# Gated cross-attention and gated feed-forward block over sixteen batches

A Trainium2 kernel in raw Bass, and a series of changes to it. Each change is traced through the code, then its result is given.

The tensor engine issues scores ahead of time, turns their maxima to row form, recomputes the scores transposed with the maximum folded in, and multiplies the exponentials with the values, one step per batch. Vector takes the maxima, Scalar copies PSUM and computes exponentials, Pool prepares keys, queries and the attention residual, and Sync moves data through DRAM scratch. `bank_table` walks the order written in `STEP` and gives each score `s`, transposed score `t`, turn `T` and weighted product `P` a PSUM bank together with `held`, that bank's earlier occupant. `bank_free` makes the tensor engine wait until the reader of `held` is done, and counting semaphores order the other transfers. A gated feed-forward network over four chunks of tokens follows, with its first matmuls overlapping the last attention step.

## The inputs

The reference program's inputs, by name, type and shape:

~~~text
x: float32 [16, 128, 256]
ctx_2048: float32 [16, 128, 256]
g_xattn: float32 [1]
g_ffn: float32 [1]
L0_xattn_gamma: float32 []
L0_ffn_gate_w: float32 [256, 768]
L0_ffn_up_w: float32 [256, 768]
L0_ffn_down_w: float32 [768, 256]
L0_ffn_gate_scale: float32 [768]
L0_ffn_up_scale: float32 [768]
L0_ffn_down_scale: float32 [256]
~~~

## The kernel

This version passes the check below.

~~~python
import concourse.bass as bass
from concourse import mybir
from contextlib import ExitStack
NB = 16
D = 128
L = 256
NH = 8
DH = D // NH
P = 128
LT = L // P
NG = 4
PAR = 2
FILLS = LT * NG
LEAD = 14
ASIDE = 0
RING = 8
STEP = "ststststPststTstst"
ROWS = 4
SLOTW = 32
CH = 4
NCH = NB // CH
TOK = CH * P
I = 768
IT = I // P
HT = L // P
WD = 2
EPS = 1e-5
E4M3_MIN_EXP = 2.0 ** -6
E4M3_MAGIC = 1.5 * 2.0 ** 20
HALF = HT * I // 2
HALF_BINADES = (1, 2, 4, 5, 6, 8)
HALF_ROUNDED = (2, 3, 5, 6, 7, 8)
def bank_table():
    total = NB * FILLS
    order = [("s", n) for n in range(LEAD - 3)] + [("T", 0)] + [("s", n) for n in range(LEAD - 3, LEAD)]
    for b in range(NB):
        at = {"s": FILLS * b + LEAD, "t": FILLS * b, "T": b + 1, "P": b - 1}
        for kind in STEP:
            if 0 <= at[kind] < (total if kind in "st" else NB):
                order.append((kind, at[kind]))
            at[kind] += 1
    order.append(("P", NB - 1))
    last_plain = order.index(("s", total - 1))
    table, held = {}, {}
    for at, (kind, n) in enumerate(order):
        bank = at % RING
        if at > last_plain:
            bank = 2 + at % (RING - 2)
        if kind == "t" and n >= total - FILLS:
            bank = 3 + n % 3
        if kind == "P" and n >= NB - 2:
            bank = 7
        table[kind, n] = bank, held.get(bank)
        held[bank] = kind, n
    return table, held
def build(nc, x, ctx, g_xattn, g_ffn, gamma, gate_w, up_w, down_w, gate_scale, up_scale, down_scale, out):
    f32, f32r, bf16, f16, u32 = (mybir.dt.float32, mybir.dt.float32r, mybir.dt.bfloat16,
                                 mybir.dt.float16, mybir.dt.uint32)
    ALU = mybir.AluOpType
    ACT = mybir.ActivationFunctionType
    AX = mybir.AxisListType
    es = ExitStack()
    with es:
        def sb(name, shape, dt=f32):
            return es.enter_context(nc.sbuf_tensor(name, shape, dt))
        def sem(name):
            return es.enter_context(nc.semaphore(name))
        def sems(name, n):
            return [sem(f"{name}{j}") for j in range(n)]
        u_scr = nc.dram_tensor("u_scr", (NB, NH, SLOTW, L), f32, kind="Internal").ap()
        r_scr = nc.dram_tensor("r_scr", (NB, NH, L), f32, kind="Internal").ap()
        ident = sb("ident", [P, P])
        ident_b = sb("ident_b", [P, P], bf16)
        ones_b = sb("ones_b", [P, P], bf16)
        mask = sb("mask", [P, PAR])
        pick = sb("pick", [P, PAR])
        sel = sb("sel", [P, PAR, P], bf16)
        mhalf = sb("mhalf", [P, CH])
        x_sb = sb("x_sb", [P, NB, L])
        c_sb = sb("c_sb", [P, NB, L])
        km = sb("km", [P, 2, PAR, L])
        qn = sb("qn", [P, 2, L])
        qm = sb("qm", [P, 4, PAR, L])
        neg_max = sb("neg_max", [P, 2, FILLS * PAR, 2])
        nm_parts = sb("nm_parts", [P, LT, P], bf16)
        max_t = sb("max_t", [P, 2, L], bf16)
        p_t = sb("p_t", [P, 2, FILLS, PAR * L])
        v_t = sb("v_t", [P, 3, LT, NH, SLOTW])
        u_sb = sb("u_sb", [P, 2, PAR, L])
        u_n = sb("u_n", [P, 2, CH, L])
        r_n = sb("r_n", [P, 2, CH, L])
        s_sp = sb("s_sp", [P, 2, CH * NH * L // P])
        r_sp = sb("r_sp", [P, 2, CH * NH * L // P])
        r_inv = sb("r_inv", [P, 2, CH * NH * L // P])
        stats = sb("stats", [P, NB, 6])
        mv = sb("mv", [P, NB, 2])
        veps = sb("veps", [P, NB])
        rstd = sb("rstd", [P, NB])
        stats2 = sb("stats2", [P, NB, 6])
        mv2 = sb("mv2", [P, NB, 2])
        veps2 = sb("veps2", [P, NB])
        rstd2 = sb("rstd2", [P, NB])
        neg_m2 = sb("neg_m2", [P, NB])
        shift2 = sb("shift2", [P, NB])
        xn2 = sb("xn2", [P, CH, L])
        gates = sb("gates", [P, 3])
        tanhs = sb("tanhs", [P, 2])
        c_att = sb("c_att", [P, 1])
        gs = sb("gs", [P, IT])
        us = sb("us", [P, IT])
        gs_half = sb("gs_half", [P, IT])
        gus = sb("gus", [P, IT])
        ds_row = sb("ds_row", [P, L])
        w_all = sb("w_all", [P, 3, HT * I])
        w_exp = sb("w_exp", [P, 3, HT * I])
        w_gu = sb("w_gu", [P, 2, HT * I], f16)
        wg, wu = (w_gu[:, m].rearrange("p (t n) -> p t n", t=HT) for m in range(2))
        wd = sb("wd", [P, IT, L], f32r)
        f_hi = sb("f_hi", [P, IT, TOK], f32r)
        f_lo = sb("f_lo", [P, IT, TOK], f32r)
        x_t = w_exp[:].rearrange("p m n -> p (m n)")[:, 0:NCH * HT * TOK].bitcast(f16).rearrange(
            "p (c a t n) -> p c a t n", c=NCH, a=2, t=HT)
        th, ga, fu = (sb(name, [P, 2, TOK]) for name in ("th", "ga", "fu"))
        yo, o_sb = (p_t[:, 1, CH * m:CH * (m + 1), :].rearrange("p (s a) n -> p s (a n)", s=2) for m in range(2))
        ps = es.enter_context(nc.psum_tensor("ps", [P, 8, 512], f32))
        PS_T, PS_Y = 4, 6
        PS_T0 = 0
        bank_of, last_use = bank_table()
        def gate_bank(n, m):
            return (2, 6)[m] if n == 0 else (0 if n % 2 else 2) + m
        GROUPS = ((0, 1), (1, 4), (4, 8), (8, 12), (12, 16))
        def group_of(b):
            return [n for n, (lo, hi) in enumerate(GROUPS) if lo <= b < hi][0]
        x_in = sems("x_in", len(GROUPS))
        c_in = sems("c_in", len(GROUPS))
        gates_in = sem("gates_in")
        scales_in = sem("scales_in")
        w_in = sems("w_in", 3)
        consts = sem("consts")
        masks_ok = sem("masks_ok")
        sel_ok = sem("sel_ok")
        tanh_ok = sem("tanh_ok")
        coef_ok = sem("coef_ok")
        st1_ok = sem("st1_ok")
        ag1_ok = sem("ag1_ok")
        v1_ok = sem("v1_ok")
        r1_ok = sem("r1_ok")
        qn_ok = sem("qn_ok")
        qm_ok = sem("qm_ok")
        k_ok = sem("k_ok")
        s_ok = sems("s_ok", NG)
        max_ok = sem("max_ok")
        mx_hi = sem("mx_hi")
        mx_ok = sem("mx_ok")
        m_ok = sem("m_ok")
        mt_sb = sem("mt_sb")
        vt_sb = sem("vt_sb")
        st_ok = sems("st_ok", NG)
        exp_ok = sem("exp_ok")
        pv_ok = sem("pv_ok")
        u_ok = sem("u_ok")
        u_out = sems("u_out", 4)
        sum_in = sems("sum_in", 2)
        inv_ok = sem("inv_ok")
        rec_ok = sem("rec_ok")
        rec_out = sems("rec_out", 2)
        un_in = sems("un_in", 2)
        rn_in = sems("rn_in", 2)
        att_ok = sem("att_ok")
        x1_ok = sem("x1_ok")
        w_and = sem("w_and")
        w_exp_ok = sem("w_exp_ok")
        w_sum = sem("w_sum")
        w_ok = sem("w_ok")
        st2_ok = sem("st2_ok")
        ag2_ok = sem("ag2_ok")
        v2_ok = sem("v2_ok")
        r2_ok = sem("r2_ok")
        sh2_ok = sem("sh2_ok")
        n2_ok = sem("n2_ok")
        t_ok = sem("t_ok")
        hi_ok = sem("hi_ok")
        lo_ok = sem("lo_ok")
        gu_ok = sem("gu_ok")
        th_ok = sem("th_ok")
        ga_ok = sem("ga_ok")
        fu_ok = sem("fu_ok")
        fh_ok = sem("fh_ok")
        fl_ok = sem("fl_ok")
        fl_last = sem("fl_last")
        y_ok = sem("y_ok")
        yo_ok = sem("yo_ok")
        o_ok = sem("o_ok")
        last_ok = sem("last_ok")
        out_ok = sem("out_ok")
        block = es.enter_context(nc.Block())
        @block.sync
        def _(sp):
            def load(src, dst, done, n):
                lo, hi = GROUPS[n]
                sp.dma_start(dst[:, lo:hi, :], src[lo:hi].rearrange("b p l -> p b l")).then_inc(done[n], 16)
            for n in range(2):
                load(x, x_sb, x_in, n)
                load(ctx, c_sb, c_in, n)
            for j, src in enumerate((g_xattn, g_ffn, gamma)):
                sp.dma_start(gates[:, j:j + 1], src.rearrange("(a c) -> a c", c=1).broadcast_to([P, 1])
                             ).then_inc(gates_in, 16)
            for n in range(2, len(GROUPS)):
                load(x, x_sb, x_in, n)
                load(ctx, c_sb, c_in, n)
            for m, w in enumerate((gate_w, up_w, down_w)):
                src = w.rearrange("(t p) n -> p t n", p=P)
                sp.dma_start(w_all[:, m].rearrange("p (t n) -> p t n", t=src.shape[1]), src).then_inc(w_in[m], 16)
            for dst, src in ((gs, gate_scale), (us, up_scale)):
                sp.dma_start(dst[:], src.rearrange("(t p) -> p t", p=P),
                             allow_slow_non_contiguous=True).then_inc(scales_in, 16)
            sp.dma_start(ds_row[:], down_scale.rearrange("(a c) -> a c", a=1).broadcast_to([P, L])
                         ).then_inc(scales_in, 16)
            def save_u(b):
                sp.wait_ge(u_ok, b + 1)
                for e in range(PAR):
                    dst = u_scr[b].rearrange("(g e) r q -> g e r q", e=PAR)[:, e]
                    sp.dma_start(dst, u_sb[:, b % 2, e, :]
                                 ).then_inc(u_out[b % 4], 16)
            def load_sums(c):
                for b in range(CH * c, CH * (c + 1)):
                    sp.wait_ge(u_out[b % 4], 32 * (b // 4 + 1))
                if c >= 2:
                    sp.wait_ge(inv_ok, c - 1)
                sp.dma_start(s_sp[:, c % 2, :], u_scr[CH * c:CH * (c + 1), :, 0, :].rearrange("b h q -> (b h) q")
                             ).then_inc(sum_in[c % 2], 16)
            def load_heads(c):
                if c >= 2:
                    sp.wait_ge(x1_ok, c - 1)
                for j in range(CH):
                    sp.dma_start(u_n[:, c % 2, j, :], u_scr[CH * c + j, :, 1:1 + DH, :]).then_inc(un_in[c % 2], 16)
            def save_reciprocals(c):
                sp.wait_ge(rec_ok, c + 1)
                sp.dma_start(r_scr[CH * c:CH * (c + 1)].rearrange("b h q -> (b h) q"), r_sp[:, c % 2, :]
                             ).then_inc(rec_out[c % 2], 16)
            def load_reciprocals(c):
                sp.wait_ge(rec_out[c % 2], 16 * (c // 2 + 1))
                for j in range(CH):
                    src = r_scr[CH * c + j].rearrange("h (a q) -> h a q", a=1).broadcast_to([NH, DH, L])
                    sp.dma_start(r_n[:, c % 2, j, :], src).then_inc(rn_in[c % 2], 16)
            for b in range(NB):
                save_u(b)
                c, k = divmod(b, CH)
                if k == 3:
                    load_sums(c)
                    load_heads(c)
                if k == 1 and c > 0:
                    save_reciprocals(c - 1)
                    load_reciprocals(c - 1)
            save_reciprocals(NCH - 1)
            load_reciprocals(NCH - 1)
            def store(c):
                if c < NCH - 2:
                    sp.wait_ge(o_ok, c + 1)
                for q in range(CH):
                    if c >= NCH - 2:
                        sp.wait_ge(last_ok, 1 if c < NCH - 1 else 2 + q // 2)
                    sp.dma_start(out[CH * c + q], o_sb[:, c % 2, L * q:L * (q + 1)]).then_inc(out_ok, 16)
            for c in range(NCH):
                store(c)
            sp.wait_ge(out_ok, 16 * NB)
        @block.gpsimd
        def _(pool):
            nc.gpsimd.memset(ident[:], 0.0).then_inc(consts, 1)
            pool.wait_ge(consts, 1)
            nc.gpsimd.affine_select(out=ident[:], in_=ident[:], compare_op=ALU.not_equal, fill=1.0, base=0,
                                    pattern=[[-1, P]], channel_multiplier=1).then_inc(consts, 1)
            nc.gpsimd.memset(mhalf[:], -0.5).then_inc(consts, 1)
            nc.gpsimd.memset(ones_b[:], 1.0).then_inc(consts, 1)
            pool.wait_ge(consts, 4)
            nc.gpsimd.tensor_copy(ident_b[:], ident[:]).then_inc(consts, 1)
            def pow_group(n):
                lo, hi = GROUPS[n]
                pool.wait_ge(ag1_ok, hi)
                nc.gpsimd.tensor_scalar(veps[:, lo:hi], mv[:, lo:hi, 1], EPS, None, ALU.add).then_inc(v1_ok, 1)
                pool.wait_ge(v1_ok, n + 1)
                nc.gpsimd.tensor_tensor(rstd[:, lo:hi], veps[:, lo:hi], mhalf[:, 0:hi - lo], ALU.pow).then_inc(r1_ok, 1)
            def keys(b):
                pool.wait_ge(masks_ok, 1)
                pool.wait_ge(c_in[group_of(b)], 16)
                if b >= 2:
                    pool.wait_ge(max_ok, FILLS * (b - 1))
                for e in range(PAR):
                    nc.gpsimd.tensor_scalar(km[:, b % 2, e, :], c_sb[:, b, :], mask[:, e:e + 1], 1.0,
                                            ALU.mult, ALU.mult).then_inc(k_ok, 1)
            def queries(b):
                pool.wait_ge(r1_ok, group_of(b) + 1)
                if b >= 2:
                    pool.wait_ge(max_ok, FILLS * (b - 1))
                nc.gpsimd.tensor_scalar(qn[:, b % 2, :], x_sb[:, b, :], mv[:, b, 0:1], rstd[:, b:b + 1],
                                        ALU.subtract, ALU.mult).then_inc(qn_ok, 1)
                if b >= 4:
                    pool.wait_ge(exp_ok, FILLS * (b - 3))
                pool.wait_ge(qn_ok, b + 1)
                for e in range(PAR):
                    nc.gpsimd.tensor_scalar(qm[:, b % 4, e, :], qn[:, b % 2, :], mask[:, e:e + 1], 1.0,
                                            ALU.mult, ALU.mult).then_inc(qm_ok, 1)
            keys(0)
            pow_group(0)
            queries(0)
            keys(1)
            pow_group(1)
            queries(1)
            nc.gpsimd.memset(nm_parts[:], 0.0).then_inc(consts, 1)
            nc.gpsimd.memset(v_t[:].rearrange("p s t h c -> p (s t h c)"), 0.0).then_inc(consts, 1)
            pool.wait_ge(consts, 7)
            nc.gpsimd.memset(v_t[:].rearrange("p s t h c -> p (s t h) c")[:, :, 0:1], 1.0).then_inc(consts, 1)
            def rounded(k):
                m, part = k // 2, slice(HALF * (k % 2), HALF * (k % 2 + 1))
                raw, exp = w_all[:, m, part], w_exp[:, m, part]
                to = wd[:].rearrange("p t n -> p (t n)")[:, part] if m == WD else w_gu[:, m, part]
                pool.wait_ge(w_exp_ok, k + 1)
                nc.gpsimd.tensor_tensor(raw, raw, exp, ALU.add).then_inc(w_sum, 1)
                pool.wait_ge(w_sum, k + 1)
                nc.gpsimd.tensor_tensor(to, raw, exp, ALU.subtract).then_inc(w_ok, 1)
            def attention(c):
                pool.wait_ge(un_in[c % 2], 16 * CH * (c // 2 + 1))
                pool.wait_ge(rn_in[c % 2], 16 * CH * (c // 2 + 1))
                u, r = (a[:, c % 2].rearrange("p h l -> p (h l)") for a in (u_n, r_n))
                nc.gpsimd.tensor_tensor(u, u, r, ALU.mult).then_inc(att_ok, 1)
                pool.wait_ge(att_ok, c + 1)
                x1 = x_sb[:, CH * c:CH * (c + 1), :].rearrange("p h l -> p (h l)")
                nc.gpsimd.tensor_tensor(x1, u, x1, ALU.add).then_inc(x1_ok, 1)
            def rstd_chunk(c):
                pool.wait_ge(ag2_ok, CH * (c + 1))
                at = slice(CH * c, CH * (c + 1))
                nc.gpsimd.tensor_scalar(neg_m2[:, at], mv2[:, at, 0], -1.0, None, ALU.mult)
                nc.gpsimd.tensor_scalar(veps2[:, at], mv2[:, at, 1], EPS, None, ALU.add).then_inc(v2_ok, 1)
                pool.wait_ge(v2_ok, c + 1)
                nc.gpsimd.tensor_tensor(rstd2[:, at], veps2[:, at], mhalf[:], ALU.pow).then_inc(r2_ok, 1)
                pool.wait_ge(r2_ok, c + 1)
                nc.gpsimd.tensor_tensor(shift2[:, at], neg_m2[:, at], rstd2[:, at], ALU.mult).then_inc(sh2_ok, 1)
            def norm_apply_first():
                for t in range(CH):
                    q = t
                    nc.gpsimd.tensor_scalar(xn2[:, q, :], x_sb[:, t, :], mv2[:, t, 0:1], rstd2[:, t:t + 1],
                                            ALU.subtract, ALU.mult).then_inc(n2_ok, 1)
            for b in range(NB):
                if b + 2 < NB:
                    if b + 2 in (2, 4, 8, 12) and group_of(b + 2) > 1:
                        pow_group(group_of(b + 2))
                    keys(b + 2)
                    queries(b + 2)
                if b in HALF_ROUNDED:
                    rounded(HALF_ROUNDED.index(b))
                if b == 9:
                    attention(0)
                if b == 12:
                    rstd_chunk(0)
                    norm_apply_first()
                if b == 13:
                    attention(1)
            rstd_chunk(1)
            attention(2)
            def result(c):
                pool.wait_ge(yo_ok, c + 1)
                x1 = x_sb[:, CH * c:CH * (c + 1), :].rearrange("p h l -> p (h l)")
                nc.gpsimd.tensor_tensor(o_sb[:, c % 2, :], yo[:, c % 2, :], x1, ALU.add).then_inc(o_ok, 1)
            for c in range(NCH):
                for it in range(IT):
                    if c == NCH - 1 and it == IT - 1:
                        break
                    n = IT * c + it
                    pool.wait_ge(fh_ok, n + 1)
                    nc.gpsimd.tensor_tensor(f_lo[:, it, :], fu[:, it % 2, :], f_hi[:, it, :].bitcast(f32),
                                            ALU.subtract).then_inc(fl_ok, 1)
                    if c == 0 and it == 4:
                        rstd_chunk(2)
                    if c == 1 and it == 2:
                        attention(3)
                    if c == 2 and it == 0:
                        rstd_chunk(3)
                    if it == 4 and 0 < c < NCH - 1:
                        result(c - 1)
        @block.scalar
        def _(act):
            act.wait_ge(gates_in, 48)
            nc.scalar.activation(tanhs[:], gates[:, 0:2], ACT.Tanh).then_inc(tanh_ok, 1)
            def max_out(b):
                act.wait_ge(m_ok, b + 1)
                if b >= 2:
                    act.wait_ge(exp_ok, FILLS * (b - 1))
                nc.scalar.copy(max_t[:, b % 2, :], ps[:, bank_of["T", b][0], 0:L]).then_inc(mt_sb, 1)
            def v_out(b):
                act.wait_ge(consts, 8)
                if b >= 3:
                    act.wait_ge(pv_ok, b - 2)
                src = ps[:, bank_of["T", b][0], L:2 * L].rearrange("p (t h d) -> p t h d", t=LT, h=NH)
                nc.scalar.copy(v_t[:, b % 3, :, :, 1:1 + DH], src).then_inc(vt_sb, 1)
            def exps(b, i):
                n = FILLS * b + i
                act.wait_ge(st_ok[(n + ASIDE) % NG], n // NG + 1)
                if b >= 2 and i == 0:
                    act.wait_ge(pv_ok, b - 1)
                nc.scalar.activation(p_t[:, b % 2, i, :], ps[:, bank_of["t", n][0], :], ACT.Exp,
                                     scale=DH ** -0.5).then_inc(exp_ok, 1)
            def u_save(b):
                act.wait_ge(pv_ok, b + 1)
                if b >= 2:
                    act.wait_ge(u_out[(b - 2) % 4], 32 * ((b - 2) // 4 + 1))
                nc.scalar.copy(u_sb[:, b % 2].rearrange("p e q -> p (e q)"), ps[:, bank_of["P", b][0], :]).then_inc(u_ok, 1)
            def gate_tanh(n, it):
                act.wait_ge(gu_ok, n + 1)
                if n >= 2:
                    act.wait_ge(ga_ok, n - 1)
                nc.scalar.activation(th[:, it % 2, :], ps[:, gate_bank(n, 0), :], ACT.Tanh,
                                     scale=gs_half[:, it:it + 1]).then_inc(th_ok, 1)
            def fused_high(n, it):
                act.wait_ge(fu_ok, n + 1)
                nc.scalar.copy(f_hi[:, it, :], fu[:, it % 2, :]).then_inc(fh_ok, 1)
            def chunk_high(c):
                act.wait_ge(t_ok, c + 1)
                nc.scalar.copy(x_t[:, c, 0], ps[:, PS_T:PS_T + HT, :]).then_inc(hi_ok, 1)
            def norm_apply(c):
                act.wait_ge(sh2_ok, c + 1)
                act.wait_ge(t_ok, c)
                for q in range(CH):
                    t = CH * c + q
                    nc.scalar.activation(xn2[:, q, :], x_sb[:, t, :], ACT.Identity, bias=shift2[:, t:t + 1],
                                         scale=rstd2[:, t:t + 1]).then_inc(n2_ok, 1)
            max_out(0)
            v_out(0)
            for b in range(NB):
                for i in range(FILLS):
                    exps(b, i)
                    if i == 3 and b > 0:
                        u_save(b - 1)
                    if i == 5 and b + 1 < NB:
                        max_out(b + 1)
                        v_out(b + 1)
                    if i == 5 and b + 1 == NB:
                        act.wait_ge(coef_ok, 2)
                        gate_tanh(0, 0)
            for c in range(NCH):
                for it in range(IT):
                    n = IT * c + it
                    if n > 0:
                        gate_tanh(n, it)
                        fused_high(n - 1, (it - 1) % IT)
                    if n == 1:
                        u_save(NB - 1)
                    if it == 2 and c + 1 < NCH:
                        norm_apply(c + 1)
                    if it == 4 and c + 1 < NCH:
                        chunk_high(c + 1)
            fused_high(IT * NCH - 1, IT - 1)
        @block.vector
        def _(v):
            def stats_group(n):
                lo, hi = GROUPS[n]
                v.wait_ge(x_in[n], 16)
                for b in range(lo, hi):
                    nc.vector.bn_stats(stats[:, b, :], x_sb[:, b, :]).then_inc(st1_ok, 1)
                for b in range(lo, hi):
                    v.wait_ge(st1_ok, b + 1)
                    nc.vector.bn_aggr(mv[:, b, :], stats[:, b, :]).then_inc(ag1_ok, 1)
            def reduce_max(b, i):
                n = FILLS * b + i
                t, g = divmod(i, NG)
                v.wait_ge(s_ok[g], n // NG + 1)
                at = PAR * (NG * t + g)
                nc.vector.tensor_reduce(neg_max[:, b % 2, at:at + PAR, 0],
                                        ps[:, bank_of["s", n][0], :].rearrange("p (e l) -> p e l", e=PAR),
                                        axis=AX.X, op=ALU.max, negate=True).then_inc(max_ok, 1)
            def split_max(b):
                v.wait_ge(max_ok, FILLS * (b + 1))
                v.wait_ge(consts, 6)
                if b:
                    v.wait_ge(m_ok, b)
                parts = nm_parts[:].rearrange("p t (g r) -> p (t g) r", g=NG)
                high, low = (parts[:, :, r:ROWS:2] for r in range(2))
                pair = neg_max[:, b % 2].rearrange("p (m e) r -> p m e r", e=PAR)
                with nc.allow_low_precision(reason="the two bf16 parts add up to the float32 maximum"):
                    nc.vector.tensor_reduce(high, pair[:, :, :, 0:1], axis=AX.X, op=ALU.max).then_inc(mx_hi, 1)
                v.wait_ge(mx_hi, 2 * b + 1)
                nc.vector.tensor_reduce(pair[:, :, :, 1], parts[:, :, 0:ROWS].rearrange("p m (e r) -> p m e r", r=2)[:, :, :, 0:1],
                                        axis=AX.X, op=ALU.max, negate=True).then_inc(mx_hi, 1)
                v.wait_ge(mx_hi, 2 * b + 2)
                with nc.allow_low_precision(reason="the two bf16 parts add up to the float32 maximum"):
                    nc.vector.tensor_reduce(low, pair, axis=AX.X, op=ALU.add).then_inc(mx_ok, 1)
            def binades(k):
                m, part = k // 2, slice(HALF * (k % 2), HALF * (k % 2 + 1))
                raw, exp = w_all[:, m, part], w_exp[:, m, part]
                v.wait_ge(w_in[m], 16)
                nc.vector.tensor_scalar(exp.bitcast(u32), raw.bitcast(u32), 0x7F800000, None,
                                        ALU.bitwise_and).then_inc(w_and, 1)
                v.wait_ge(w_and, k + 1)
                nc.vector.tensor_scalar(exp, exp, E4M3_MIN_EXP, E4M3_MAGIC,
                                        ALU.max, ALU.mult).then_inc(w_exp_ok, 1)
            def reciprocals(c):
                v.wait_ge(sum_in[c % 2], 16 * (c // 2 + 1))
                nc.vector.reciprocal(r_inv[:, c % 2, :], s_sp[:, c % 2, :]).then_inc(inv_ok, 1)
                v.wait_ge(inv_ok, c + 1)
                if c >= 2:
                    v.wait_ge(rec_out[c % 2], 16 * (c // 2))
                nc.vector.tensor_scalar(r_sp[:, c % 2, :], r_inv[:, c % 2, :], c_att[:, 0:1], None,
                                        ALU.mult).then_inc(rec_ok, 1)
            def norm_chunk(c):
                v.wait_ge(x1_ok, c + 1)
                tiles = range(CH * c, CH * (c + 1))
                for t in tiles:
                    nc.vector.bn_stats(stats2[:, t, :], x_sb[:, t, :]).then_inc(st2_ok, 1)
                for t in tiles:
                    v.wait_ge(st2_ok, t + 1)
                    nc.vector.bn_aggr(mv2[:, t, :], stats2[:, t, :]).then_inc(ag2_ok, 1)
            def chunk_low(c, bank=PS_T):
                v.wait_ge(hi_ok, c + 1)
                nc.vector.tensor_tensor(x_t[:, c, 1], ps[:, bank:bank + HT, :], x_t[:, c, 0],
                                        ALU.subtract).then_inc(lo_ok, 1)
            v.wait_ge(consts, 4)
            nc.vector.tensor_reduce(mask[:], ident[:].rearrange("p (g e d) -> p e g d", g=NG, e=PAR),
                                    axis=AX.XY, op=ALU.add).then_inc(masks_ok, 1)
            pairs = ident[:].rearrange("p (g r) -> p g r", g=NG)
            for e in range(PAR):
                nc.vector.tensor_reduce(pick[:, e:e + 1], pairs[:, :, 2 * e:2 * e + 2], axis=AX.XY,
                                        op=ALU.add).then_inc(sel_ok, 1)
            v.wait_ge(sel_ok, 2)
            for e in range(PAR):
                nc.vector.tensor_scalar(sel[:, e, :], ones_b[:], pick[:, e:e + 1], None, ALU.mult).then_inc(sel_ok, 1)
            stats_group(0)
            stats_group(1)
            def between(b):
                if b == 0:
                    v.wait_ge(tanh_ok, 1)
                    nc.vector.tensor_tensor(c_att[:], tanhs[:, 0:1], gates[:, 2:3], ALU.mult).then_inc(coef_ok, 1)
                if b in (0, 3, 7):
                    stats_group({0: 2, 3: 3, 7: 4}[b])
                if b in HALF_BINADES:
                    binades(HALF_BINADES.index(b))
                if b in (7, 11, 15):
                    v.wait_ge(coef_ok, 1)
                    reciprocals((b - 7) // CH)
                if b == 9:
                    v.wait_ge(scales_in, 48)
                    nc.vector.tensor_scalar(ds_row[:], ds_row[:], tanhs[:, 1:2], None, ALU.mult)
                    nc.vector.tensor_scalar(gs_half[:], gs[:], 0.5, None, ALU.mult).then_inc(coef_ok, 1)
                    v.wait_ge(coef_ok, 2)
                    nc.vector.tensor_tensor(gus[:], gs_half[:], us[:], ALU.mult).then_inc(coef_ok, 1)
                if b == 12:
                    norm_chunk(0)
            for b in range(NB):
                for i in range(FILLS):
                    reduce_max(b, i)
                    if i == 0 and b > 1:
                        split_max(b - 1)
                    if i == 1 and b > 0:
                        between(b - 1)
                if b in (0, NB - 1):
                    split_max(b)
            between(NB - 1)
            v.wait_ge(t_ok, 1)
            nc.vector.tensor_copy(x_t[:, 0, 0], ps[:, PS_T0:PS_T0 + HT, :]).then_inc(hi_ok, 1)
            chunk_low(0, PS_T0)
            norm_chunk(1)
            v.wait_ge(coef_ok, 3)
            def scale_out(c):
                v.wait_ge(y_ok, c + 1)
                if c >= 2:
                    v.wait_ge(o_ok, c - 1)
                scale = ds_row[:].rearrange("p (a b l) -> p a b l", a=1, b=1).broadcast_to([P, 2, 2, L])
                nc.vector.tensor_tensor(yo[:, c % 2, :].rearrange("p (a b l) -> p a b l", a=2, b=2),
                                        ps[:, PS_Y:PS_Y + 2, :].rearrange("p a (b l) -> p a b l", b=2),
                                        scale, ALU.mult).then_inc(yo_ok, 1)
            for c in range(NCH):
                for it in range(IT):
                    n = IT * c + it
                    v.wait_ge(th_ok, n + 1)
                    nc.vector.scalar_tensor_tensor(ga[:, it % 2, :], th[:, it % 2, :], 1.0,
                                                   ps[:, gate_bank(n, 0), :], ALU.add, ALU.mult).then_inc(ga_ok, 1)
                    v.wait_ge(ga_ok, n + 1)
                    if n >= 2:
                        v.wait_ge(fl_ok, n - 1)
                    nc.vector.scalar_tensor_tensor(fu[:, it % 2, :], ps[:, gate_bank(n, 1), :],
                                                   gus[:, it:it + 1], ga[:, it % 2, :],
                                                   ALU.mult, ALU.mult).then_inc(fu_ok, 1)
                    if c == 0 and it == 4:
                        reciprocals(3)
                    if c > 0 and it == 1:
                        scale_out(c - 1)
                    if c == NCH - 1 and it == 3:
                        v.wait_ge(yo_ok, c)
                        v.wait_ge(out_ok, 16 * CH * (c - 1))
                        x1 = x_sb[:, CH * (c - 1):CH * c, :].rearrange("p h l -> p (h l)")
                        nc.vector.tensor_tensor(o_sb[:, (c - 1) % 2, :], yo[:, (c - 1) % 2, :], x1,
                                                ALU.add).then_inc(last_ok, 1)
                    if it == 4 and c + 1 < NCH:
                        chunk_low(c + 1)
                    if (c, it) in ((0, 3), (1, 5)):
                        norm_chunk(c + 2)
            v.wait_ge(fh_ok, IT * NCH)
            nc.vector.tensor_tensor(f_lo[:, IT - 1, :], fu[:, (IT - 1) % 2, :], f_hi[:, IT - 1, :].bitcast(f32),
                                    ALU.subtract).then_inc(fl_last, 1)
            v.wait_ge(o_ok, NCH - 2)
            last = (NCH - 1) % 2
            for n in range(2):
                half = slice(2 * L * n, 2 * L * (n + 1))
                y, o = yo[:, last, half], o_sb[:, last, half]
                v.wait_ge(y_ok, NCH + n)
                nc.vector.tensor_tensor(y.rearrange("p (b l) -> p b l", b=2),
                                        ps[:, PS_Y + n, :].rearrange("p (b l) -> p b l", b=2),
                                        ds_row[:].rearrange("p (b l) -> p b l", b=1).broadcast_to([P, 2, L]),
                                        ALU.mult).then_inc(yo_ok, 1)
                v.wait_ge(yo_ok, NCH + n)
                t = CH * (NCH - 1) + 2 * n
                nc.vector.tensor_tensor(o, y, x_sb[:, t:t + 2, :].rearrange("p h l -> p (h l)"),
                                        ALU.add).then_inc(last_ok, 1)
        @block.tensor
        def _(pe):
            def bank_free(held):
                if held is not None and held[0] == "s":
                    pe.wait_ge(max_ok, held[1] + 1)
                if held is not None and held[0] == "t":
                    pe.wait_ge(exp_ok, held[1] + 1)
                if held is not None and held[0] == "T":
                    pe.wait_ge(mt_sb, held[1] + 1)
                    pe.wait_ge(vt_sb, held[1] + 1)
                if held is not None and held[0] == "P":
                    pe.wait_ge(u_ok, held[1] + 1)
            def scores(n):
                if n >= FILLS * NB:
                    return
                b, i = divmod(n, FILLS)
                t, g = divmod(i, NG)
                if i == 0:
                    pe.wait_ge(k_ok, PAR * (b + 1))
                    pe.wait_ge(qn_ok, b + 1)
                bank, held = bank_of["s", n]
                bank_free(held)
                rows = slice(SLOTW * g, SLOTW * (g + 1))
                nc.tensor.matmul(ps[:, bank, :], qn[rows, b % 2, P * t:P * (t + 1)],
                                 km[rows, b % 2].rearrange("p e l -> p (e l)"), start=True, stop=True).then_inc(s_ok[g], 1)
            def scores_t(n):
                b, i = divmod(n, FILLS)
                t, g = i // NG, (i + ASIDE) % NG
                if i == 0:
                    pe.wait_ge(mt_sb, b + 1)
                    pe.wait_ge(qm_ok, PAR * (b + 1))
                bank, held = bank_of["t", n]
                bank_free(held)
                rows, head = slice(SLOTW * g, SLOTW * (g + 1)), slice(SLOTW * g, SLOTW * g + ROWS)
                nc.tensor.matmul(ps[:, bank, :], c_sb[rows, b, P * t:P * (t + 1)],
                                 qm[rows, b % 4].rearrange("p e l -> p (e l)"), start=True, stop=False)
                for e in range(PAR):
                    last = nc.tensor.matmul(ps[:, bank, L * e:L * (e + 1)], sel[head, e, :], max_t[head, b % 2, :],
                                            start=False, stop=(e == PAR - 1))
                last.then_inc(st_ok[g], 1)
            def turn(b):
                pe.wait_ge(mx_ok, b + 1)
                pe.wait_ge(c_in[group_of(b)], 16)
                bank, held = bank_of["T", b]
                bank_free(held)
                for t in range(LT):
                    nc.tensor.matmul(ps[:, bank, P * t:P * (t + 1)], nm_parts[:, t, :], ident_b[:],
                                     start=True, stop=True)
                for t in range(LT):
                    last = nc.tensor.transpose(ps[:, bank, L + P * t:L + P * (t + 1)], c_sb[:, b, P * t:P * (t + 1)],
                                               ident[:])
                last.then_inc(m_ok, 1)
            def weighted(b):
                pe.wait_ge(exp_ok, FILLS * (b + 1))
                pe.wait_ge(vt_sb, b + 1)
                bank, held = bank_of["P", b]
                bank_free(held)
                for e in range(PAR):
                    for t in range(LT):
                        for g in range(NG):
                            i = NG * t + (g - ASIDE) % NG
                            last = nc.tensor.matmul(ps[SLOTW * g:SLOTW * (g + 1), bank, L * e:L * (e + 1)],
                                                    v_t[:, b % 3, t, PAR * g + e, :],
                                                    p_t[:, b % 2, i, L * e:L * (e + 1)],
                                                    start=(t == 0), stop=(t == LT - 1))
                last.then_inc(pv_ok, 1)
            def transposes(c, bank=PS_T):
                pe.wait_ge(n2_ok, CH * (c + 1))
                for q in range(CH):
                    for ht in range(HT):
                        last = nc.tensor.transpose(ps[:, bank + ht, P * q:P * (q + 1)],
                                                   xn2[:, q, P * ht:P * (ht + 1)], ident[:])
                last.then_inc(t_ok, 1)
            def gate_up(c, it):
                n = IT * c + it
                if it == 0:
                    pe.wait_ge(lo_ok, c + 1)
                if n >= 2:
                    pe.wait_ge(fu_ok, n - 1)
                for m, w in enumerate((wg, wu)):
                    for j in range(2 * HT):
                        ht, part = j // 2, j % 2
                        last = nc.tensor.matmul(ps[:, gate_bank(n, m), :], w[:, ht, P * it:P * (it + 1)],
                                                x_t[:, c, part, ht, :], start=(j == 0), stop=(j == 2 * HT - 1))
                last.then_inc(gu_ok, 1)
            pe.wait_ge(consts, 5)
            for n in range(LEAD - 3):
                scores(n)
            turn(0)
            pe.wait_ge(sel_ok, 4)
            for n in range(LEAD - 3, LEAD):
                scores(n)
            for b in range(NB):
                n, m = FILLS * b, FILLS * b + LEAD
                scores(m)
                scores_t(n)
                scores(m + 1)
                scores_t(n + 1)
                scores(m + 2)
                scores_t(n + 2)
                scores(m + 3)
                scores_t(n + 3)
                if b > 0:
                    weighted(b - 1)
                if b == NB - 1:
                    pe.wait_ge(w_ok, 6)
                    for half in range(2):
                        bank_free(last_use[gate_bank(0, half)])
                    gate_up(0, 0)
                scores(m + 4)
                scores_t(n + 4)
                scores(m + 5)
                scores_t(n + 5)
                if b + 1 < NB:
                    turn(b + 1)
                scores(m + 6)
                scores_t(n + 6)
                scores(m + 7)
                scores_t(n + 7)
                if b == NB - 2:
                    pe.wait_ge(max_ok, FILLS * NB)
                    for bank in range(PS_T0, PS_T0 + HT):
                        bank_free(last_use[bank])
                    transposes(0, PS_T0)
                if b == NB - 1:
                    gate_up(0, 1)
            weighted(NB - 1)
            def down(c, it):
                if c == NCH - 1 and it == IT - 1:
                    pe.wait_ge(fl_last, 1)
                else:
                    pe.wait_ge(fl_ok, IT * c + it + 1)
                if it == 0:
                    if c > 0:
                        pe.wait_ge(yo_ok, c)
                for q in range(CH):
                    for part, f in enumerate((f_hi, f_lo)):
                        last = nc.tensor.matmul(ps[:, PS_Y + q // 2, L * (q % 2):L * (q % 2 + 1)],
                                                f[:, it, P * q:P * (q + 1)], wd[:, it, :],
                                                start=(it == 0 and part == 0 and q % 2 == 0),
                                                stop=(it == IT - 1 and part == 1 and q % 2 == 1),
                                                skip_group_check=True)
                    if c == NCH - 1 and it == IT - 1 and q == 1:
                        last.then_inc(y_ok, 1)
                if it == IT - 1:
                    last.then_inc(y_ok, 1)
            for c in range(NCH):
                for it in range(IT):
                    if IT * c + it >= 2:
                        gate_up(c, it)
                    if c == 0 and it == 2:
                        pe.wait_ge(u_ok, NB)
                    if it >= 3:
                        down(c, it - 3)
                    elif c > 0:
                        down(c - 1, it + 3)
                    if it == 4 and c + 1 < NCH:
                        transposes(c + 1)
            for it in range(3, IT):
                down(NCH - 1, it)
_INS = ["x", "ctx_2048", "g_xattn", "g_ffn", "L0_xattn_gamma", "L0_ffn_gate_w", "L0_ffn_up_w", "L0_ffn_down_w",
        "L0_ffn_gate_scale", "L0_ffn_up_scale", "L0_ffn_down_scale"]
def kernel(**inputs):
    import numpy as np
    import concourse.bacc as bacc
    from concourse import mybir
    from concourse.bass_utils import run_bass_kernel_spmd
    nc = bacc.Bacc("TRN2", target_bir_lowering=False, num_devices=1)
    arrays, args = {}, []
    for name in _INS:
        a = np.ascontiguousarray(inputs[name])
        if a.ndim == 0:
            a = a.reshape(1)
        arrays[f"in_{name}"] = a
        args.append(nc.dram_tensor(f"in_{name}", a.shape, mybir.dt.from_np(a.dtype), kind="ExternalInput").ap())
    shape = (NB, D, L)
    result = nc.dram_tensor("out_x", shape, mybir.dt.float32, kind="ExternalOutput").ap()
    build(nc, *args, result)
    r = run_bass_kernel_spmd(nc, [arrays], core_ids=[0])
    return r.results[0]["out_x"]
~~~

## The check

Each version is built for the chip and then run in the instruction-level simulator with its race detector on. The run must end, and the outputs must be finite and agree with the reference within bounds. A version can fail by a data race (a PSUM bank conflict among them), a semaphore race, a deadlock, NaN or inf, wrong values, a read of memory that it has not written, or a refusal by the build. The simulator fills memory that was never written with NaN and refuses most reads of bytes that still belong to an earlier tile.

## Change 1, to the kernel above

~~~diff
--- before.py
+++ after.py
@@ -148,14 +148,14 @@
         qn_ok = sem("qn_ok")
         qm_ok = sem("qm_ok")
         k_ok = sem("k_ok")
-        s_ok = sems("s_ok", NG)
+        s_ok = sem("s_ok")
         max_ok = sem("max_ok")
         mx_hi = sem("mx_hi")
         mx_ok = sem("mx_ok")
         m_ok = sem("m_ok")
         mt_sb = sem("mt_sb")
         vt_sb = sem("vt_sb")
-        st_ok = sems("st_ok", NG)
+        st_ok = sem("st_ok")
         exp_ok = sem("exp_ok")
         pv_ok = sem("pv_ok")
         u_ok = sem("u_ok")
@@ -284,18 +284,18 @@
                 pool.wait_ge(masks_ok, 1)
                 pool.wait_ge(c_in[group_of(b)], 16)
                 if b >= 2:
-                    pool.wait_ge(max_ok, FILLS * (b - 1))
+                    pool.wait_ge(s_ok, FILLS * (b - 1))
                 for e in range(PAR):
                     nc.gpsimd.tensor_scalar(km[:, b % 2, e, :], c_sb[:, b, :], mask[:, e:e + 1], 1.0,
                                             ALU.mult, ALU.mult).then_inc(k_ok, 1)
             def queries(b):
                 pool.wait_ge(r1_ok, group_of(b) + 1)
                 if b >= 2:
-                    pool.wait_ge(max_ok, FILLS * (b - 1))
+                    pool.wait_ge(s_ok, FILLS * (b - 1))
                 nc.gpsimd.tensor_scalar(qn[:, b % 2, :], x_sb[:, b, :], mv[:, b, 0:1], rstd[:, b:b + 1],
                                         ALU.subtract, ALU.mult).then_inc(qn_ok, 1)
                 if b >= 4:
-                    pool.wait_ge(exp_ok, FILLS * (b - 3))
+                    pool.wait_ge(st_ok, FILLS * (b - 3))
                 pool.wait_ge(qn_ok, b + 1)
                 for e in range(PAR):
                     nc.gpsimd.tensor_scalar(qm[:, b % 4, e, :], qn[:, b % 2, :], mask[:, e:e + 1], 1.0,
@@ -384,7 +384,7 @@
             def max_out(b):
                 act.wait_ge(m_ok, b + 1)
                 if b >= 2:
-                    act.wait_ge(exp_ok, FILLS * (b - 1))
+                    act.wait_ge(st_ok, FILLS * (b - 1))
                 nc.scalar.copy(max_t[:, b % 2, :], ps[:, bank_of["T", b][0], 0:L]).then_inc(mt_sb, 1)
             def v_out(b):
                 act.wait_ge(consts, 8)
@@ -394,7 +394,7 @@
                 nc.scalar.copy(v_t[:, b % 3, :, :, 1:1 + DH], src).then_inc(vt_sb, 1)
             def exps(b, i):
                 n = FILLS * b + i
-                act.wait_ge(st_ok[(n + ASIDE) % NG], n // NG + 1)
+                act.wait_ge(st_ok, n + 1)
                 if b >= 2 and i == 0:
                     act.wait_ge(pv_ok, b - 1)
                 nc.scalar.activation(p_t[:, b % 2, i, :], ps[:, bank_of["t", n][0], :], ACT.Exp,
@@ -462,7 +462,7 @@
             def reduce_max(b, i):
                 n = FILLS * b + i
                 t, g = divmod(i, NG)
-                v.wait_ge(s_ok[g], n // NG + 1)
+                v.wait_ge(s_ok, n + 1)
                 at = PAR * (NG * t + g)
                 nc.vector.tensor_reduce(neg_max[:, b % 2, at:at + PAR, 0],
                                         ps[:, bank_of["s", n][0], :].rearrange("p (e l) -> p e l", e=PAR),
@@ -633,7 +633,7 @@
                 bank_free(held)
                 rows = slice(SLOTW * g, SLOTW * (g + 1))
                 nc.tensor.matmul(ps[:, bank, :], qn[rows, b % 2, P * t:P * (t + 1)],
-                                 km[rows, b % 2].rearrange("p e l -> p (e l)"), start=True, stop=True).then_inc(s_ok[g], 1)
+                                 km[rows, b % 2].rearrange("p e l -> p (e l)"), start=True, stop=True).then_inc(s_ok, 1)
             def scores_t(n):
                 b, i = divmod(n, FILLS)
                 t, g = i // NG, (i + ASIDE) % NG
@@ -648,7 +648,7 @@
                 for e in range(PAR):
                     last = nc.tensor.matmul(ps[:, bank, L * e:L * (e + 1)], sel[head, e, :], max_t[head, b % 2, :],
                                             start=False, stop=(e == PAR - 1))
-                last.then_inc(st_ok[g], 1)
+                last.then_inc(st_ok, 1)
             def turn(b):
                 pe.wait_ge(mx_ok, b + 1)
                 pe.wait_ge(c_in[group_of(b)], 16)
@@ -694,11 +694,10 @@
                         last = nc.tensor.matmul(ps[:, gate_bank(n, m), :], w[:, ht, P * it:P * (it + 1)],
                                                 x_t[:, c, part, ht, :], start=(j == 0), stop=(j == 2 * HT - 1))
                 last.then_inc(gu_ok, 1)
-            pe.wait_ge(consts, 5)
+            pe.wait_ge(consts, 2)
             for n in range(LEAD - 3):
                 scores(n)
             turn(0)
-            pe.wait_ge(sel_ok, 4)
             for n in range(LEAD - 3, LEAD):
                 scores(n)
             for b in range(NB):
@@ -706,24 +705,24 @@
                 scores(m)
                 scores_t(n)
                 scores(m + 1)
+                scores(m + 2)
                 scores_t(n + 1)
-                scores(m + 2)
                 scores_t(n + 2)
-                scores(m + 3)
                 scores_t(n + 3)
-                if b > 0:
-                    weighted(b - 1)
                 if b == NB - 1:
                     pe.wait_ge(w_ok, 6)
                     for half in range(2):
                         bank_free(last_use[gate_bank(0, half)])
                     gate_up(0, 0)
+                scores_t(n + 4)
+                scores(m + 3)
                 scores(m + 4)
-                scores_t(n + 4)
+                if b > 0:
+                    weighted(b - 1)
+                if b + 1 < NB:
+                    turn(b + 1)
                 scores(m + 5)
                 scores_t(n + 5)
-                if b + 1 < NB:
-                    turn(b + 1)
                 scores(m + 6)
                 scores_t(n + 6)
                 scores(m + 7)
~~~

The change merges `s_ok` and `st_ok` into one semaphore each, moves several buffer-reuse waits onto them, trims the PE's startup waits and reorders its steps, with `STEP` unchanged. Two things are to be checked: whether each `held` that `bank_free` waits on is still the bank's last occupant in the PE's new order, and whether `ident_b` and `sel` are written before `turn` and `scores_t` read them.

`STEP` numbers a full step 0 to 17, and entry k takes the bank of entry k - 8. The PE now issues 0, 1, 2, 4, 3, 5, 7, 10, 6, 9, 8, 13, 11, 12, 14 to 17. In every pair (0,8), (1,9) up to (9,17) the lower comes first, and steps do not overlap. Step 0, without `P`, keeps its pairs too. In step 14 the moved entries `t` 116, `P` 13, `T` 15 and `t` 117 use banks 5, 4, 7 and 6; in step 15 `t` 124 and `P` 14 use 4 and 7. No bank's sequence changes, so `held` is still its last occupant. Scores and transposed scores still ascend and matmuls complete in program order, so a single count reaching `n + 1` covers number n, and each moved reuse wait covers every matmul that reads the old slot. The earlier `turn(b + 1)` needs at most score 8b + 16, `scores(m + 2)`, which is issued before it.

`ident_b` is the fifth `consts` increment. `turn(0)` waits for `mx_ok`, which `split_max(0)` posts behind `v.wait_ge(consts, 6)`. Both `sel` writes precede `split_max(0)` on the FIFO vector queue. `scores_t(0)` waits for `mt_sb`, posted by `max_out(0)` after `m_ok`, hence after `turn(0)` and that `mx_ok`.

Verdict: it passes the check.

Result: the version passed the check.

## Change 2, on top of change 1

~~~diff
--- before.py
+++ after.py
@@ -694,10 +694,11 @@
                         last = nc.tensor.matmul(ps[:, gate_bank(n, m), :], w[:, ht, P * it:P * (it + 1)],
                                                 x_t[:, c, part, ht, :], start=(j == 0), stop=(j == 2 * HT - 1))
                 last.then_inc(gu_ok, 1)
-            pe.wait_ge(consts, 2)
+            pe.wait_ge(consts, 5)
             for n in range(LEAD - 3):
                 scores(n)
             turn(0)
+            pe.wait_ge(sel_ok, 4)
             for n in range(LEAD - 3, LEAD):
                 scores(n)
             for b in range(NB):
@@ -705,24 +706,24 @@
                 scores(m)
                 scores_t(n)
                 scores(m + 1)
+                scores_t(n + 1)
                 scores(m + 2)
-                scores_t(n + 1)
                 scores_t(n + 2)
+                scores(m + 3)
                 scores_t(n + 3)
+                if b > 0:
+                    weighted(b - 1)
                 if b == NB - 1:
                     pe.wait_ge(w_ok, 6)
-                    for half in range(2):
-                        bank_free(last_use[gate_bank(0, half)])
+                    for m in range(2):
+                        bank_free(last_use[gate_bank(0, m)])
                     gate_up(0, 0)
+                scores(m + 4)
                 scores_t(n + 4)
-                scores(m + 3)
-                scores(m + 4)
-                if b > 0:
-                    weighted(b - 1)
+                scores(m + 5)
+                scores_t(n + 5)
                 if b + 1 < NB:
                     turn(b + 1)
-                scores(m + 5)
-                scores_t(n + 5)
                 scores(m + 6)
                 scores_t(n + 6)
                 scores(m + 7)
~~~

The change restores the PE's earlier step order and startup waits, keeps the single `s_ok` and `st_ok`, and renames a loop variable in the last step from `half` to `m`. Two things are to be checked: whether `scores(m + 4)` through `scores(m + 7)` receive indices counted from `FILLS * b + LEAD` in every step, and whether the PE's order agrees with the `STEP` that `bank_table` reads.

Each step sets `n, m = FILLS * b, FILLS * b + LEAD`, so `m` is 134 at `b` = 15 and every score call would return at 128. Within that step `for m in range(2):` rebinds the same name and leaves 1. The calls after `gate_up(0, 0)` therefore become `scores(5)` to `scores(8)`, which issue matmuls.

`scores(5)` has i = 5, so t = 1, g = 1, rows 32 to 63, and no wait for i = 0. It is entry 5 of `order`: bank 5, `held` None, so `bank_free` waits for nothing. Bank 5 currently belongs to `scores_t(122)`, since 3 + 122 % 3 = 5, with rows 64 to 95. The PE's furthest wait on the exponentials is `exp_ok` 121, taken by `scores_t(123)` for bank 3; the waits for `w_ok` and `lo_ok` concern earlier work. Nothing orders fill 122 before this write. The Trainium skill's PSUM page says different row tiles cannot write one bank at the same time.

The second place holds: the issue order matches `STEP`. The stray score races with fill 122 in bank 5.

Verdict: it fails with a data race.

Result: the version failed with a data race.

~~~text
PsumBankConflict: PSUM bank conflict (core 0): PE WRITE(ps) and the earlier PE WRITE(ps) both use PSUM bank 5, partitions 0-31, and nothing orders them: the earlier instruction is PE instruction #793 and engine PE is only synchronized with PE instructions through #787. PSUM collision: two Tensor Engine matmuls from different row tiles (stationary operands at SBUF partitions 64 and 32, tiling mode 32x128) write the same PSUM bank quadrant (partitions 0-127 and 0-127) without ordering. The PE array runs different row tiles of one tiling mode concurrently; on trn2 this is NRT error 1004 (PSUM_COLLISION) at 4 or more fp32 columns per matmul and silently wrong sums at 1-2 columns. Order the two with a semaphore wait, or put them on different banks. (neuron-cc's scheduler fences such pairs, in a pass concourse does not run; Tile serializes the accesses to each PSUM bank.)
[cut]
~~~

## Change 3, to the kernel above

~~~diff
--- before.py
+++ after.py
@@ -381,13 +381,9 @@
         def _(act):
             act.wait_ge(gates_in, 48)
             nc.scalar.activation(tanhs[:], gates[:, 0:2], ACT.Tanh).then_inc(tanh_ok, 1)
-            def max_out(b):
-                act.wait_ge(m_ok, b + 1)
-                if b >= 2:
-                    act.wait_ge(exp_ok, FILLS * (b - 1))
-                nc.scalar.copy(max_t[:, b % 2, :], ps[:, bank_of["T", b][0], 0:L]).then_inc(mt_sb, 1)
             def v_out(b):
-                act.wait_ge(consts, 8)
+                act.wait_ge(consts, 5)
+                act.wait_ge(qm_ok, PAR * (b + 1))
                 if b >= 3:
                     act.wait_ge(pv_ok, b - 2)
                 src = ps[:, bank_of["T", b][0], L:2 * L].rearrange("p (t h d) -> p t h d", t=LT, h=NH)
@@ -423,15 +419,13 @@
                     t = CH * c + q
                     nc.scalar.activation(xn2[:, q, :], x_sb[:, t, :], ACT.Identity, bias=shift2[:, t:t + 1],
                                          scale=rstd2[:, t:t + 1]).then_inc(n2_ok, 1)
-            max_out(0)
             v_out(0)
             for b in range(NB):
                 for i in range(FILLS):
                     exps(b, i)
-                    if i == 3 and b > 0:
+                    if i == 4 and b > 0:
                         u_save(b - 1)
-                    if i == 5 and b + 1 < NB:
-                        max_out(b + 1)
+                    if i == 4 and b + 1 < NB:
                         v_out(b + 1)
                     if i == 5 and b + 1 == NB:
                         act.wait_ge(coef_ok, 2)
~~~

The change deletes `max_out` and its calls, makes `v_out` wait on `qm_ok` and a lower `consts` count, and moves `u_save` and `v_out` to `i == 4`. Two things are to be checked: whether every wait on `mt_sb` in `scores_t` and `bank_free` has an increment to satisfy it, and whether `v_out` reads its bank only after the transposes in `turn` have completed.

The only `.then_inc(mt_sb, 1)` stood in `max_out`, so `mt_sb` now stays 0. `scores_t(0)` executes `pe.wait_ge(mt_sb, b + 1)` with target 1, and the PE would stop there for good, after fifteen scores and `turn(0)`. That deadlock is a second fault. The first scalar copy needs nothing from the PE, so it runs before the queues can come to a standstill.

`v_out(0)` copies columns 256 to 511 of the bank of `T` 0, entry 11 of `order`: bank 3, first occupied by score 3. The wait on `m_ok` was in `max_out`. What remains is `consts` 5 and `qm_ok` 2, both posted by Pool. `queries(0)` posts `qn_ok`, which lets the PE begin `scores(0)`, and only two 256-column products later `qm_ok` is 2. No PE instruction is ordered before the copy. Bank 3 gets its first data from the fourth score, and the transposes wait on `split_max(0)`, behind `consts` 6, which Pool issues after `queries(1)`. The copy reads PSUM that has not been written.

Verdict: it reads memory that it has not written, or goes out of bounds.

Result: the version read memory that it had not written, or went out of bounds.

~~~text
RuntimeError: Attempt to read data for psum tensor ps (id: 1) accessed memory that's uninitialized
~~~
